# A change to a kernel

A Trainium2 kernel in raw Bass. Each change is traced through the code before it is run; then its result is given, and at the end why.

## The inputs

From the reference program:

~~~python
kernel_name = 'mk_xattn_ffn_d1_seqx_r2_65e051'
~~~

The reference program's inputs, by name, type and shape:

~~~text
x: float32 [32, 256, 512]
ctx_1024: float32 [32, 256, 512]
L0_xattn_Wt: float32 [256, 256]
L0_xattn_Wp: float32 [256, 256]
L0_xattn_Wg: float32 [256, 256]
L0_xattn_Wz: float32 [8, 32, 32]
L0_xattn_gamma: float32 [256]
L0_xattn_beta: float32 [256]
L0_ffn_w_gate: float32 [1408, 512]
L0_ffn_w_up: float32 [1408, 512]
L0_ffn_w_down: float32 [512, 1408]
~~~

## The kernel

This version passes the check below. Parts that the changes do not touch are left out, as marked.

~~~python
from contextlib import ExitStack
import concourse.bass as bass
from concourse import mybir
P = 128
F32 = mybir.dt.float32
F16 = mybir.dt.float16
F32R = mybir.dt.float32r
U32 = mybir.dt.uint32
ALU = mybir.AluOpType
ACT = mybir.ActivationFunctionType
AX_X = mybir.AxisListType.X
RMAX = bass.bass_isa.ReduceOp.max
BLK = 16
# ... lines 14 to 21 left out
QS = 2.0 ** 10
def at_least(eng, sem, n):
    if isinstance(n, int) and n <= 0:
        return
    eng.wait_ge(sem, n)
# ... lines 27 to 29 left out
def build(nc, x, ctx_in, Wt, Wp, Wg, Wz, gamma, beta, w_gate, w_up, w_down, out):
    NB, C, D = x.shape
    H = w_gate.shape[0]
    G = Wz.shape[0]
    CG = C // G
    HT = C // P
    NT = NB * HT
    KD = D // P
    KH = H // P
    GROUPS = 4
    GW = H // GROUPS
    XB, HB = D // BLK, H // BLK
    SETS = [(0, 4), (4, 4), (8, 3)]
    assert HT == 2 and KD == 4 and KH == 11 and GW <= 512 and GW % BLK == 0 and CG == 32
    WCOLS = KD * H
    WCH = WCOLS // H
    HALF = WCOLS // 2
    PARTS = ((0, 0), (0, 1), (1, 0))
    with ExitStack() as stack:
        def sb(name, shape, dt=F32):
            return stack.enter_context(nc.sbuf_tensor(name, shape, dt))
        def psum(name, shape, dt=F32):
            return stack.enter_context(nc.psum_tensor(name, shape, dt))
        def sem(name):
            return stack.enter_context(nc.semaphore(name))
        pairs = psum("pairs", [P, 2, 2, 512])
        tbank = psum("tbank", [P, 2, 4, P])
# ... lines 57 to 62 stand in the diff
        snap_minus = sb("snap_minus", [P, 1])
        gb = sb("gb", [P, 2, HT])
        early = sb("early", [P, 2 * GW + 2 * D])
        w_nat = early[:, 0:3 * HT * C].rearrange("p (n h c) -> p n h c", n=3, h=HT)
        wz_bd = sb("wz_bd", [P, HT, P])
# ... lines 68 to 74 stand in the diff
        w_max = sb("w_max", [P, 3, 2])
        w_pow = sb("w_pow", [P, 3, 2])
        w_unit = sb("w_unit", [P, 3])
        x_in = sb("x_in", [P, HT, D])
        c_in = sb("c_in", [P, HT, D])
        xc = sb("xc", [P, HT, D])
        q = sb("q", [P, HT, D])
        q_parts = [sb(f"q_{part}", [P, HT, D], F32R) for part in ("hi", "lo")]
        c_parts = [sb(f"c_{part}", [P, HT, D], F32R) for part in ("hi", "lo")]
# ... lines 84 to 86 left out
        p_sb = sb("p_sb", [P, D])
# ... lines 88 to 103 left out
        xT = [[sb(f"xT{s}_{part}", [P, KD, P], F16) for part in ("hi", "lo")] for s in range(2)]
        silu = early[:, 0:2 * GW].rearrange("p (a b) -> p a b", a=2)
        h = sb("h", [P, H])
        hm = sb("hm", [P, H])
        hq = sb("hq", [P, H])
        h_amax = sb("h_amax", [P, HB])
        h_scale = sb("h_scale", [P, HB])
        h_rinv = sb("h_rinv", [P, HB])
        h_unit = sb("h_unit", [P, HB])
        h_row = sb("h_row", [P, 2])
        h_pow = sb("h_pow", [P, 2])
        o_unit = sb("o_unit", [P, 2])
# ... lines 116 to 122 stand in the diff
        diag_zeroed = sem("diag_zeroed")
        vectors_loaded = sem("vectors_loaded")
# ... lines 125 to 130 stand in the diff
        w_rowmax_done = sem("w_rowmax_done")
        w_allmax_done = sem("w_allmax_done")
        w_scale_done = sem("w_scale_done")
        w_rinv_done = sem("w_rinv_done")
        w_small = sem("w_small")
        w_unit_done = sem("w_unit_done")
        w_y_done = sem("w_y_done")
        w_exp_done = sem("w_exp_done")
        w_snap_done = sem("w_snap_done")
        w_t_done = sem("w_t_done")
        w_r_done = sem("w_r_done")
# ... lines 142 to 147 stand in the diff
        ln1_stats = sem("ln1_stats")
        ln1_mean = sem("ln1_mean")
# ... lines 150 to 161 left out
        p_copied = sem("p_copied")
        u_copied = sem("u_copied")
        pg_summed = sem("pg_summed")
# ... lines 165 to 190 left out
        x_lo_done = sem("x_lo_done")
# ... lines 192 to 216 left out
        c_dram = ctx_in.rearrange("b (h p) d -> b p h d", p=P)
# ... lines 218 to 222 left out
        def over_block(ap):
            n = ap.shape[1]
            return ap.unsqueeze(2).to_broadcast([P, n, BLK])
        weight_sets = []
        for m in range(3):
            if m < 2:
                for r in range(KH):
                    cols = [r * D + k * P for k in range(KD)]
                    weight_sets.append((m, cols, (cols[-1] + P - 1) // H,
                                        [w1[m][part][:, :, r * P:(r + 1) * P] for part in range(2)]))
            else:
                for r in range(KD):
                    for k0, nk in SETS:
# ... lines 236 to 247 stand in the diff
            def load_x(b):
                at_least(sp, q_norm, HT * b)
                at_least(sp, xc_ready, HT * b)
                sp.dma_start(x_in[:], x_dram[b]).then_inc(x_loaded, 16)
            def load_ctx(b):
                at_least(sp, c_ready, HT * b)
                at_least(sp, xc_ready, HT * b)
# ... lines 255 to 261 stand in the diff
                else:
                    r, rest = divmod(HALF, D)
                    whole = dst[:, 0:r * D] if n == 0 else dst[:, rest:]
                    part = dst[:, r * D:] if n == 0 else dst[:, 0:rest]
                    sp.dma_start(whole.rearrange("p (r k) -> p r k", k=D),
                                 raw_dram[m][:, n * (r + 1):n * (r + 1) + r, :]).then_inc(raw_loaded[f], 16)
                    sp.dma_start(part, raw_dram[m][:, r, n * rest:(n + 1) * rest]).then_inc(raw_loaded[f], 16)
            def store(j, s):
# ... lines 270 to 293 stand in the diff
                    j = HT * i + s
                    if ahead and s == 0:
                        load_x(i + 2)
                    if ahead and s == 1:
                        load_ctx(i + 2)
                    if not isinstance(j, int) or j > 0:
                        store(j - 1, 1 - s)
            body(0)
            with sp.Fori(1, NB - 2) as i:
# ... lines 303 to 305 left out
            store(NT - 1, 1)
            for s in range(2):
# ... lines 308 to 314 stand in the diff
                    if n == 1:
                        pe.wait_ge(c_ready, (t - s) + HT)
# ... lines 317 to 323 stand in the diff
                                           start=(k == 0 and wpart == 0 and part == 0), stop=(k == HT - 1 and wpart == 1))
                    mm.then_inc(done, 1)
            def group_means(t):
                pe.wait_ge(u_copied, t + 1)
                pe.wait_ge(pg_summed, t + 1)
                pe.wait_ge(rowst_ready, t + 1)
                pe.matmul(ubank[:, 0:3], gmean[:, :], rowst[:, :], start=True, stop=True).then_inc(grp_done, 1)
            def group_spread(t):
                pe.wait_ge(sq_steps, 2 * t + 2)
                pe.wait_ge(grp_copied, t + 1)
                pe.matmul(ubank[:, 4:5], gmean[:, :], att[:, 1:2], start=True, stop=True).then_inc(spread_done, 1)
            def turn_x(t, bank):
                pe.wait_ge(xq_ready, t + 1)
                for k in range(KD):
                    mm = pe.transpose(bank[:, k * P:(k + 1) * P], xq[:, k * P:(k + 1) * P], ident[:, :])
                mm.then_inc(x_turned, 1)
            def turn_h(j, r):
                pe.wait_ge(hq_ready, 3 * j + r + 1)
                k0, nk = SETS[r]
                for k in range(nk):
                    mm = pe.transpose(tbank[:, (r + 1) % 2, k, :], hq[:, (k0 + k) * P:(k0 + k + 1) * P], ident[:, :])
                mm.then_inc(h_turned, 1)
            def hidden(j, s, c):
                pair = (s + 1 + c) % 2
                for k in range(KD):
                    for part, wpart in PARTS:
                        for n in range(2):
                            mm = pe.matmul(pairs[:, pair, n, 0:GW], xT[s][part][:, k, :],
                                           w1[n][wpart][:, k, c * GW:(c + 1) * GW],
                                           start=(k == 0 and part == 0 and wpart == 0), stop=(k == KD - 1 and part == 1))
                mm.then_inc(gu_done, 1)
            def output(j):
                at_least(pe, o_ready, j)
                for r, (k0, nk) in enumerate(SETS):
                    pe.wait_ge(h_lo_done, 3 * j + r + 1)
                    for k in range(k0, k0 + nk):
                        for part, wpart in PARTS:
# ... lines 361 to 366 stand in the diff
                for k in range(HT):
                    for s in range(HT):
                        mm = pe.transpose(tbank[:, n, k * HT + s, :], w_nat[:, 1 + n, s, k * P:(k + 1) * P], ident[:, :])
                mm.then_inc(attw_in_psum, 1)
            pe.wait_ge(diag_loaded, 16 * G)
            for s in range(HT):
                mm = pe.transpose(obank[:, s * P:(s + 1) * P], wz_bd[:, s, :], ident[:, :])
            mm.then_inc(attw_in_psum, 1)
            pe.wait_ge(attw_copied, 3)
            pe.wait_ge(attw_split, 1)
            for k in range(HT):
                for s in range(HT):
                    mm = pe.matmul(tbank[:, 0, k * HT + s, :], w_nat[:, 0, s, k * P:(k + 1) * P], wzT[:, s, :],
                                   start=True, stop=True)
# ... lines 381 to 402 stand in the diff
                    j = HT * i + s
# ... lines 404 to 410 stand in the diff
                            pe.wait_ge(pg_summed, j + 3)
# ... lines 412 to 417 stand in the diff
                            turn_h(j - 1, c - 1)
                        if c == 1 and more:
                            group_means(j + 2)
                        if c == 2 and more:
                            group_spread(j + 2)
# ... lines 423 to 428 stand in the diff
            with pe.Fori(1, NB - 2) as i:
                body(i)
# ... lines 431 to 433 left out
                pe.wait_ge(h_lo_done, 3 * (NT - 1) + max(r - 1, 0))
                turn_h(NT - 1, r)
# ... lines 436 to 445 stand in the diff
                at_least(act, v_ready, t)
                nc.scalar.copy(u_sb[:, :], ubank[:, :]).then_inc(u_copied, 1)
            def affine(t):
                act.wait_ge(aff_steps, 8 * t + 8)
                at_least(act, x1_ready, t)
                nc.scalar.activation(v_sb[:, :], u_sb[:, :], ACT.Identity, bias=att[:, 10:11],
                                     scale=att[:, 8:9]).then_inc(v_ready, 1)
            def split_hi(dst, bank, n, turned, count, done):
                act.wait_ge(turned, count)
                nc.scalar.copy(dst, tbank[:, bank, 0:n, :]).then_inc(done, 1)
            def ctx_hi(b):
                act.wait_ge(c_loaded, 16 * b + 16)
                at_least(act, u_done, HT * b)
                nc.scalar.copy(c_parts[0][:, :, :], c_in[:, :, :]).then_inc(c_hi_done, 1)
            def q_hi(b):
                act.wait_ge(q_norm, HT * b + HT)
                at_least(act, p_done, HT * b)
                nc.scalar.copy(q_parts[0][:, :, :], q[:, :, :]).then_inc(q_hi_done, 1)
# ... lines 464 to 469 stand in the diff
                               obank[:, 0:HT * P] if n == 2 else src.rearrange("p a b -> p (a b)")).then_inc(attw_copied, 1)
                if n == 1:
                    ctx_hi(0)
            q_hi(0)
            act.wait_ge(consts_made, 1)
# ... lines 475 to 486 stand in the diff
                if n == 5:
                    snap(xm[:, :], x_exp_done, 1, x_snap_done)
                if n == 7:
                    act.wait_ge(x_turned, 1)
                    nc.scalar.copy(xT[0][0][:, :, :].rearrange("p k n -> p (k n)"), obank[:, :]).then_inc(x_hi_done, 1)
# ... lines 492 to 494 left out
            def body(i):
                ahead = not isinstance(i, int) or i + 2 < NB
                more = not isinstance(i, int) or i + 1 < NB
                for s in range(HT):
                    j = HT * i + s
                    first = isinstance(j, int) and j == 0
                    if more:
                        copy_p(j + 2, s)
                    if not first:
# ... lines 504 to 506 left out
                    if ahead and s == 1:
                        ctx_hi(i + 2)
# ... lines 509 to 516 stand in the diff
                            k0, nk = SETS[c - 1]
                            split_hi(hT[0][:, k0:k0 + nk, :], c % 2, nk, h_turned, 3 * (j - 1) + c, h_hi_done)
# ... lines 519 to 522 left out
                    if more or s == 0:
                        split_hi(xT[1 - s][0][:, :, :], 0, KD, x_turned, j + 2, x_hi_done)
# ... lines 525 to 533 left out
        def _(dve):
            def to_y(y, src, rinv, done):
                nc.vector.scalar_tensor_tensor(out=blocks(y), in0=blocks(src), scalar=SNAP_BELOW, in1=over_block(rinv),
                                               op0=ALU.mult, op1=ALU.mult).then_inc(done, 1)
            def power(m, y, done):
                nc.vector.tensor_scalar(m.bitcast(U32), y.bitcast(U32), EXPONENT, None, ALU.bitwise_and).then_inc(done, 1)
# ... lines 540 to 544 left out
            def to_q(q_out, y, scale, factor, done):
                nc.vector.scalar_tensor_tensor(out=blocks(q_out), in0=blocks(y), scalar=-factor, in1=over_block(scale),
                                               op0=ALU.mult, op1=ALU.mult).then_inc(done, 1)
            def block_max(dst, src, done):
                nc.vector.tensor_reduce(dst, blocks(src), AX_X, ALU.max, apply_absolute_value=True).then_inc(done, 1)
            def fp4_scale(dst, amax, done):
                nc.vector.tensor_scalar(dst, amax, SIXTH, TINY, ALU.mult, ALU.max).then_inc(done, 1)
            def split_lo(dst, hi, bank, n, hi_done, count, done):
                dve.wait_ge(hi_done, count)
                nc.vector.tensor_tensor(dst, tbank[:, bank, 0:n, :], hi, ALU.subtract).then_inc(done, 1)
            def ln1(b):
                dve.wait_ge(x_loaded, 16 * b + 16)
                for s in range(HT):
                    nc.vector.bn_stats(ln1_st[:, s, :], x_in[:, s, :]).then_inc(ln1_stats, 16 // HT)
                for s in range(HT):
                    wait_apart(dve, vectors_loaded, ln1_stats, 16 * b + 16)
                    nc.vector.bn_aggr(ln1_mv[:, s, :], ln1_st[:, s, :]).then_inc(ln1_mean, 1)
            def normalise1(b):
                dve.wait_ge(ln1_rstd, b + 1)
                at_least(dve, q_ready, HT * b)
# ... lines 565 to 576 stand in the diff
                nc.vector.bn_stats(u_st[:, :], u_sb[:, :]).then_inc(u_stats, 1)
            def u_mean(t):
                wait_apart(dve, vectors_loaded, u_stats, t + 1)
                nc.vector.bn_aggr(rowst[:, 1:3], u_st[:, :]).then_inc(rowst_ready, 1)
            def copy_group(t):
                dve.wait_ge(grp_done, t + 1)
                at_least(dve, aff_steps, 8 * t)
                nc.vector.tensor_copy(grp[:, :], ubank[:, 0:3]).then_inc(grp_copied, 1)
            def variance(t):
                dve.wait_ge(spread_done, t + 1)
                dve.wait_ge(aff_steps, 8 * t + 2)
                nc.vector.scalar_tensor_tensor(out=att[:, 11:12], in0=ubank[:, 4:5], scalar=grp[:, 2:3], in1=att[:, 3:4],
                                               op0=ALU.add, op1=ALU.mult).then_inc(w_ready, 1)
# ... lines 590 to 594 left out
            def x1_moments(t):
                wait_apart(dve, vectors_loaded, x1_ready, t + 1)
                nc.vector.bn_stats(ln2_st[:, :], x1[:, t % 4, :]).then_inc(ln2_stats, 1)
            def x1_mean(t):
                wait_apart(dve, vectors_loaded, ln2_stats, t + 1)
                nc.vector.bn_aggr(ln2_mv[:, :], ln2_st[:, :]).then_inc(ln2_mean, 1)
            def normalise2(t):
                dve.wait_ge(ln2_rstd, t + 1)
                at_least(dve, xq_ready, t)
                nc.vector.tensor_scalar(xn[:, :], x1[:, t % 4, :], ln2_mv[:, 0:1], ln2_rs[:, 1:2],
                                        ALU.subtract, ALU.mult).then_inc(xn_ready, 1)
# ... lines 606 to 638 left out
            def h_units(j, s):
# ... lines 640 to 643 left out
                nc.vector.tensor_scalar(o_unit[:, s:s + 1], h_pow[:, 0:1], w_unit[:, 2:3], None,
                                        ALU.mult).then_inc(o_unit_done, 1)
                dve.wait_ge(h_inv_done, j + 1)
                nc.vector.tensor_scalar(h_unit[:, :], h_scale[:, :], h_pow[:, 1:2], QS, ALU.mult,
                                        ALU.mult).then_inc(h_unit_done, 1)
# ... lines 649 to 660 left out
            def h_finish(j):
                dve.wait_ge(h_r_done, j + 1)
                dve.wait_ge(h_unit_done, j + 1)
                for r, (k0, nk) in enumerate(SETS):
                    at_least(dve, h_turned, 3 * (j - 1) + r + 1)
                    a, b = k0 * P, (k0 + nk) * P
# ... lines 667 to 672 stand in the diff
                                               scalar=w_unit[:, 1:2], in1=silu[:, c % 2, :], op0=ALU.mult,
                                               op1=ALU.mult).then_inc(h_done, 1)
            def emit(j, s, written):
                dve.wait_ge(o_done, j + 1)
                dve.wait_ge(o_unit_done, j + 1)
                at_least(dve, o_written[s], written)
                nc.vector.scalar_tensor_tensor(out=o_sb[:, s, :], in0=obank[:, :], scalar=o_unit[:, s:s + 1],
# ... lines 680 to 685 stand in the diff
                        dve.wait_ge(raw_loaded[f], 16 if m == 2 else 32)
                    block_max(w_rinv[:, n * HB:(n + 1) * HB], staged(m, n * H, H), w_amax_done)
                dve.wait_ge(w_amax_done, WCH * m + WCH)
                fp4_scale(w_scale[m % 2][:, :], w_rinv[:, :], w_scale_done)
                dve.wait_ge(w_scale_done, m + 1)
                nc.vector.tensor_reduce(w_max[:, m, 0:1], w_scale[m % 2][:, :], AX_X, ALU.max).then_inc(w_rowmax_done, 1)
                nc.vector.reciprocal(w_rinv[:, :], w_scale[m % 2][:, :]).then_inc(w_rinv_done, 1)
                dve.wait_ge(w_rinv_done, m + 1)
            def weight_unit(m):
                dve.wait_ge(w_allmax_done, m + 1)
                power(w_pow[:, m, 0:1], w_max[:, m, 1:2], w_small)
                dve.wait_ge(w_small, 3 * m + 1)
                nc.vector.reciprocal(w_pow[:, m, 1:2], w_pow[:, m, 0:1]).then_inc(w_small, 1)
# ... lines 699 to 732 stand in the diff
                if 1 <= n <= 3 * WCH:
# ... lines 734 to 742 stand in the diff
                    dve.wait_ge(x_hi_done, 1)
                    nc.vector.tensor_tensor(xT[0][1][:, :, :].rearrange("p k n -> p (k n)"), obank[:, :],
                                            xT[0][0][:, :, :].rearrange("p k n -> p (k n)"),
                                            ALU.subtract).then_inc(x_lo_done, 1)
# ... lines 747 to 755 stand in the diff
                        copy_group(t)
                    if step == 2:
                        variance(t)
                    if step == 3:
# ... lines 760 to 770 stand in the diff
                    weight_scales((n + 1) // WCH)
            def body(i):
                more = not isinstance(i, int) or i + 1 < NB
                ahead = not isinstance(i, int) or i + 2 < NB
                for s in range(HT):
                    j = HT * i + s
                    t = j + 2
                    first = isinstance(j, int) and j == 0
                    quant_x = more or s == 0
                    if more:
                        sum_pg(t, s)
                    if not first:
# ... lines 783 to 844 left out
        def _(pool):
            nc.gpsimd.memset(wz_bd[:], 0.0).then_inc(diag_zeroed, 1)
            nc.gpsimd.memset(ident[:], 0.0).then_inc(ident_made, 1)
            pool.wait_ge(ident_made, 1)
            nc.gpsimd.affine_select(out=ident[:], in_=ident[:], compare_op=ALU.not_equal, fill=1.0, base=0,
                                    pattern=[[-1, P]], channel_multiplier=1).then_inc(ident_made, 1)
            nc.gpsimd.memset(minus_half[:], -0.5).then_inc(ident_made, 1)
            nc.gpsimd.memset(snap_minus[:], -SNAP).then_inc(ident_made, 1)
            nc.gpsimd.memset(eps_col[:], EPS).then_inc(ident_made, 1)
            nc.gpsimd.memset(gmean[:], 0.0).then_inc(ident_made, 1)
            pool.wait_ge(ident_made, 6)
# ... lines 856 to 860 left out
            pool.wait_ge(vectors_loaded, 32)
            def inverse_root(dst, var_eps, n, count, eps_done, done):
                pool.wait_ge(eps_done, count)
                nc.gpsimd.tensor_tensor(dst, var_eps, minus_half[:, 0:n], ALU.pow).then_inc(done, 1)
            def ln1(b):
                pool.wait_ge(ln1_mean, HT * b + HT)
                nc.gpsimd.tensor_tensor(ln1_rs[:, :, 0], ln1_mv[:, :, 1], eps_col[:, :], ALU.add).then_inc(ln1_eps, 1)
                at_least(pool, q_norm, HT * b)
                inverse_root(ln1_rs[:, :, 1], ln1_rs[:, :, 0], HT, b + 1, ln1_eps, ln1_rstd)
            def add_ctx(b):
                pool.wait_ge(x_loaded, 16 * b + 16)
                pool.wait_ge(c_loaded, 16 * b + 16)
                at_least(pool, x1_ready, HT * b)
                for s in range(HT):
                    nc.gpsimd.tensor_tensor(xc[:, s, :], x_in[:, s, :], c_in[:, s, :], ALU.add).then_inc(xc_ready, 1)
            def ctx_lo(b):
                pool.wait_ge(c_hi_done, b + 1)
                for s in range(HT):
                    nc.gpsimd.tensor_tensor(c_parts[1][:, s, :], c_in[:, s, :], c_parts[0][:, s, :].bitcast(F32),
                                            ALU.subtract).then_inc(c_ready, 1)
            def q_lo(b):
                pool.wait_ge(q_hi_done, b + 1)
                for s in range(HT):
                    nc.gpsimd.tensor_tensor(q_parts[1][:, s, :], q[:, s, :], q_parts[0][:, s, :].bitcast(F32),
                                            ALU.subtract).then_inc(q_ready, 1)
            def columns(t, s):
                pool.wait_ge(grp_copied, t + 1)
                at_least(pool, w_ready, t)
                at_least(pool, v_ready, t)
                nc.gpsimd.tensor_tensor(att[:, 0:1], rowst[:, 1:2], grp[:, 1:2], ALU.subtract).then_inc(sq_steps, 1)
                nc.gpsimd.tensor_scalar(att[:, 2:3], grp[:, 0:1], SCALE * CG, None, ALU.mult).then_inc(aff_steps, 1)
                pool.wait_ge(sq_steps, 2 * t + 1)
                nc.gpsimd.tensor_tensor(att[:, 1:2], att[:, 0:1], att[:, 0:1], ALU.mult).then_inc(sq_steps, 1)
                pool.wait_ge(aff_steps, 8 * t + 1)
                nc.gpsimd.tensor_tensor(att[:, 3:4], att[:, 2:3], att[:, 2:3], ALU.mult).then_inc(aff_steps, 1)
                nc.gpsimd.tensor_tensor(att[:, 4:5], att[:, 2:3], gb[:, 0, s:s + 1], ALU.mult).then_inc(aff_steps, 1)
            def columns_affine(t, s):
                pool.wait_ge(w_ready, t + 1)
                nc.gpsimd.tensor_tensor(att[:, 5:6], att[:, 11:12], eps_col[:, 0:1], ALU.add).then_inc(aff_steps, 1)
                pool.wait_ge(aff_steps, 8 * t + 4)
                nc.gpsimd.tensor_tensor(att[:, 6:7], att[:, 5:6], minus_half[:, 0:1], ALU.pow).then_inc(aff_steps, 1)
                pool.wait_ge(aff_steps, 8 * t + 5)
                nc.gpsimd.tensor_tensor(att[:, 8:9], att[:, 4:5], att[:, 6:7], ALU.mult).then_inc(aff_steps, 1)
                pool.wait_ge(aff_steps, 8 * t + 6)
                nc.gpsimd.tensor_tensor(att[:, 9:10], grp[:, 1:2], att[:, 8:9], ALU.mult).then_inc(aff_steps, 1)
                pool.wait_ge(aff_steps, 8 * t + 7)
                nc.gpsimd.tensor_tensor(att[:, 10:11], gb[:, 1, s:s + 1], att[:, 9:10], ALU.subtract).then_inc(aff_steps, 1)
            def root2(t):
                pool.wait_ge(ln2_mean, t + 1)
                nc.gpsimd.tensor_tensor(ln2_rs[:, 0:1], ln2_mv[:, 1:2], eps_col[:, 0:1], ALU.add).then_inc(ln2_eps, 1)
                inverse_root(ln2_rs[:, 1:2], ln2_rs[:, 0:1], 1, t + 1, ln2_eps, ln2_rstd)
# ... lines 912 to 934 stand in the diff
                    t = HT * i + s + 2
                    if ahead and s == 1:
                        ctx_lo(i + 2)
                        q_lo(i + 2)
                    columns(t, s)
                    columns_affine(t, s)
                    root2(t)
                    if ahead and s == 0:
                        ln1(i + 2)
                    if ahead and s == 1:
                        add_ctx(i + 2)
# ... lines 946 to 966 left out
~~~

## The check

Each version is built for the chip and then run in the instruction-level simulator with its race detector on. The run must end, and the outputs must be finite and agree with the reference within bounds. A version can fail by a data race, a semaphore race, a deadlock, NaN or inf, wrong values, a read of memory that it has not written, or a refusal by the build. The simulator fills memory that was never written with NaN and refuses most reads of bytes that still belong to an earlier tile.

## Change 1, to the kernel above

~~~diff
--- before.py
+++ after.py
@@ -57,6 +57,7 @@
         obank = psum("obank", [P, D])
         ubank = psum("ubank", [P, D])
         ident = sb("ident", [P, P])
+        minus_ident = sb("minus_ident", [P, P], F16)
         gmean = sb("gmean", [P, P])
         minus_half = sb("minus_half", [P, 2])
         eps_col = sb("eps_col", [P, 2])
@@ -68,7 +69,9 @@
         wzT = sb("wzT", [P, HT, P])
         wpT, wgT, wuT = ([sb(f"{n}_{part}", [P, HT, C], F32R) for part in ("hi", "lo")] for n in ("wpT", "wgT", "wuT"))
         w1 = [[sb(f"w_{n}_{part}", [P, KD, H], F16) for part in ("hi", "lo")] for n in ("gate", "up")]
-        w2 = [sb(f"w_down_{part}", [P, KH, D], F16) for part in ("hi", "lo")]
+        w2_parts = sb("w2_parts", [P, 2, KH, D], F16)
+        w2 = [w2_parts[:, part] for part in range(2)]
+        up_staged = w2_parts[:].rearrange("p a k n -> p (a k n)").bitcast(F32)
         raw = sb("raw", [P, 3, HALF])
         w_rinv = sb("w_rinv", [P, WCOLS // BLK])
         w_scale = [sb(f"w_scale{n}", [P, WCOLS // BLK]) for n in range(2)]
@@ -116,7 +119,7 @@
         hT_parts = sb("hT_parts", [P, 2, KH, P], F16)
         hT = [hT_parts[:, part] for part in range(2)]
         o_sb = early[:, 2 * GW:].rearrange("p (a b) -> p a b", a=2)
-        wy = (h[:, :], hq[:, :])
+        wy = (early[:, 0:H], h[:, :], hq[:, :])
         wm = (hm[:, :], hT_parts[:].rearrange("p a k n -> p (a k n)").bitcast(F32))
         consts_made = sem("consts_made")
         ident_made = sem("ident_made")
@@ -125,6 +128,7 @@
         attw_loaded = sem("attw_loaded")
         diag_loaded = sem("diag_loaded")
         raw_loaded = [sem(f"raw_loaded{f}") for f in range(6)]
+        minus_made = sem("minus_made")
         attw_in_psum = sem("attw_in_psum")
         attw_copied = sem("attw_copied")
         w_amax_done = sem("w_amax_done")
@@ -142,6 +146,7 @@
         w_q_done = sem("w_q_done")
         w_turned = sem("w_turned")
         w_hi_done = sem("w_hi_done")
+        w_rest_done = sem("w_rest_done")
         w_lo_done = sem("w_lo_done")
         x_loaded = sem("x_loaded")
         c_loaded = sem("c_loaded")
@@ -236,12 +241,18 @@
                         cols = [r * H + (k0 + k) * P for k in range(nk)]
                         weight_sets.append((m, cols, r,
                                             [w2[part][:, k0:k0 + nk, r * P:(r + 1) * P] for part in range(2)]))
-        sets_of_half = [sum(1 for m, cols, *_ in weight_sets if m * WCOLS + cols[0] < (f + 1) * HALF) for f in range(3)]
+        sets_of_half = sum(1 for m, cols, *_ in weight_sets if m * WCOLS + cols[0] < HALF)
+        def staged_half(f):
+            return up_staged[:, (f - 2) * HALF:(f - 1) * HALF] if f in (2, 3) else raw[:, (0, 1, 0, 0, 2, 0)[f], :]
         def staged(m, col, width):
-            return raw[:, (2 * m + col // HALF) % 3, col % HALF:col % HALF + width]
+            return staged_half(2 * m + col // HALF)[:, col % HALF:col % HALF + width]
         def sets_of_chunk(n):
             return [(k, m, cols, dst) for k, (m, cols, chunk, dst) in enumerate(weight_sets) if WCH * m + chunk == n]
-        PHASES = 3 * WCH + 2
+        PHASES = 3 * WCH + 1
+        FINAL = sets_of_chunk(3 * WCH - 1)
+        assert len(FINAL) == 3
+        def rest_bank(k):
+            return obank if k >= FINAL[0][0] else pairs[:, 1, k % 2, :]
         block = stack.enter_context(nc.Block())
         @block.sync
         def _(sp):
@@ -255,7 +266,7 @@
                 sp.dma_start(c_in[:], c_dram[b]).then_inc(c_loaded, 16)
             def load_raw(f):
                 m, n = divmod(f, 2)
-                dst = raw[:, f % 3, :]
+                dst = staged_half(f)
                 if m == 2:
                     sp.dma_start(dst.rearrange("p (r k) -> p r k", k=H),
                                  raw_dram[m][:, 2 * n:2 * n + 2, :]).then_inc(raw_loaded[f], 16)
@@ -270,24 +281,14 @@
                 sp.wait_ge(o_ready, j + 1)
                 sp.dma_start(o_dram[j], o_sb[:, s, :]).then_inc(o_written[s], 16)
             load_x(0)
-            load_ctx(0)
-            for n, w in enumerate((Wt, Wp, Wg)):
-                sp.dma_start(w_nat[:, n], w.rearrange("(h p) c -> p h c", p=P)).then_inc(attw_loaded, 16)
-            with nc.allow_non_contiguous_dma("512 numbers"):
-                for n, w in enumerate((gamma, beta)):
-                    sp.dma_start(gb[:, n, :], w.rearrange("(h p) -> p h", p=P)).then_inc(vectors_loaded, 16)
-            load_raw(0)
-            load_raw(1)
-            sp.wait_ge(diag_zeroed, 1)
-            for g in range(G):
-                r = (g % (P // CG)) * CG
-                sp.dma_start(wz_bd[r:r + CG, g // (P // CG), r:r + CG], Wz[g]).then_inc(diag_loaded, 16)
-            load_raw(2)
+            for f in range(2):
+                load_raw(f)
+            for f in range(2, 5):
+                load_raw(f)
             load_x(1)
             load_ctx(1)
-            for f in range(3, 6):
-                sp.wait_ge(w_turned, sets_of_half[f - 3])
-                load_raw(f)
+            sp.wait_ge(w_rest_done, sets_of_half)
+            load_raw(5)
             def body(i):
                 ahead = not isinstance(i, int) or i + 2 < NB
                 for s in range(HT):
@@ -308,7 +309,7 @@
                 sp.wait_ge(o_written[s], 16 * (NT // 2))
         @block.tensor
         def _(pe):
-            def scores(t, s):
+            def scores(t, s, pair):
                 pe.wait_ge(q_ready, (t - s) + HT)
                 for n, (wT, src, done) in enumerate(((wpT, q_parts, p_done), (wgT, c_parts, g_done),
                                                      (wuT, c_parts, u_done))):
@@ -317,7 +318,7 @@
                     if n == 2:
                         at_least(pe, u_copied, t)
                         at_least(pe, w_ready, t)
-                    dst = ubank[:, :] if n == 2 else pairs[:, s, n, :]
+                    dst = ubank[:, :] if n == 2 else pairs[:, pair, n, :]
                     for k in range(HT):
                         for wpart, part in PARTS:
                             mm = pe.matmul(dst, wT[wpart][:, k, s * P:(s + 1) * P], src[part][:, k, :],
@@ -361,6 +362,24 @@
                             mm = pe.matmul(obank[:, :], hT[part][:, k, :], w2[wpart][:, k, :],
                                            start=(k == 0 and part == 0 and wpart == 0), stop=(k == KH - 1 and part == 1))
                 mm.then_inc(o_done, 1)
+            def turn_weights(weight_set):
+                k, m, cols, _ = weight_set
+                pe.wait_ge(w_q_done, WCH * m + weight_sets[k][2] + 1)
+                at_least(pe, w_hi_done, k - 1)
+                for c, col in enumerate(cols):
+                    mm = pe.transpose(tbank[:, k % 2, c, :], staged(m, col, P), ident[:, :])
+                mm.then_inc(w_turned, 1)
+            def turn_weights_again(weight_set):
+                k, m, cols, _ = weight_set
+                at_least(pe, w_lo_done, k if weight_set in FINAL else k - 1)
+                for c, col in enumerate(cols):
+                    pe.matmul(rest_bank(k)[:, c * P:(c + 1) * P], staged(m, col, P), ident[:, :],
+                              start=(c == 0), stop=False)
+            def rest_of_weights(weight_set):
+                k, _, cols, dst = weight_set
+                pe.wait_ge(w_hi_done, k + 1)
+                pe.matmul(rest_bank(k)[:, 0:len(cols) * P].rearrange("p (c n) -> p c n", n=P), minus_ident[:, :], dst[0],
+                          start=False, stop=True).then_inc(w_rest_done, 1)
             pe.wait_ge(ident_made, 2)
             pe.wait_ge(attw_loaded, 48)
             for n in range(2):
@@ -381,22 +400,25 @@
             mm.then_inc(attw_in_psum, 1)
             pe.wait_ge(attw_split, 3)
             pe.wait_ge(consts_made, 1)
+            pe.wait_ge(minus_made, 1)
             for n in range(PHASES):
-                for k, m, cols, _ in sets_of_chunk(n - 2):
-                    pe.wait_ge(w_q_done, n - 1)
-                    at_least(pe, w_lo_done, k - 1)
-                    for c, col in enumerate(cols):
-                        mm = pe.transpose(tbank[:, k % 2, c, :], staged(m, col, P), ident[:, :])
-                    mm.then_inc(w_turned, 1)
-                t, step = divmod(n, 6)
-                if step == 0 and t < HT:
-                    scores(t, t)
+                sets = sets_of_chunk(n - 2)
+                for one, before in zip(sets + [None], [None] + sets):
+                    if one:
+                        turn_weights(one)
+                    if before:
+                        rest_of_weights(before)
+                    if one:
+                        turn_weights_again(one)
+                t, step = divmod(n - 1, 6)
+                if step == 0 and 0 <= t < HT:
+                    at_least(pe, pg_summed, t)
+                    scores(t, t, 0)
                     group_means(t)
                 if step == 1 and t < HT:
                     group_spread(t)
                 if n == 7:
                     turn_x(0, obank)
-            pe.wait_ge(w_lo_done, len(weight_sets))
             def body(i):
                 more = not isinstance(i, int) or i + 1 < NB
                 for s in range(HT):
@@ -404,7 +426,9 @@
                     first = isinstance(j, int) and j == 0
                     if more:
                         at_least(pe, h_done, GROUPS * (j - 1) + 3)
-                        scores(j + 2, s)
+                        if first:
+                            pe.wait_ge(pg_summed, 2)
+                        scores(j + 2, s, s)
                     pe.wait_ge(x_lo_done, j + 1)
                     for c in range(GROUPS):
                         if c == 1 and more:
@@ -412,6 +436,13 @@
                         else:
                             at_least(pe, h_done, GROUPS * j + (c - 1 if c else 0))
                         hidden(j, s, c)
+                        if first:
+                            a, b, last = FINAL
+                            for step, one in (((turn_weights, a), (turn_weights, b), (turn_weights_again, a)),
+                                              ((rest_of_weights, a),),
+                                              ((turn_weights, last), (turn_weights_again, b), (rest_of_weights, b)),
+                                              ((turn_weights_again, last), (rest_of_weights, last)))[c]:
+                                step(one)
                         if c > 0 and not first:
                             if c != 2:
                                 at_least(pe, h_lo_done, 3 * (j - 1) + (c - 2 if c == 3 else 0))
@@ -423,6 +454,8 @@
                     if not first:
                         output(j - 1)
                     if more or s == 0:
+                        if first:
+                            pe.wait_ge(w_lo_done, len(weight_sets))
                         at_least(pe, h_lo_done, 3 * (j - 1) + 2)
                         turn_x(j + 1, tbank[:, 0].rearrange("p k n -> p (k n)"))
             body(0)
@@ -436,10 +469,10 @@
             output(NT - 1)
         @block.scalar
         def _(act):
-            def copy_p(t, s):
+            def copy_p(t, pair):
                 act.wait_ge(p_done, t + 1)
                 at_least(act, pg_summed, t)
-                nc.scalar.copy(p_sb[:, :], pairs[:, s, 0, :]).then_inc(p_copied, 1)
+                nc.scalar.copy(p_sb[:, :], pairs[:, pair, 0, :]).then_inc(p_copied, 1)
             def copy_u(t):
                 act.wait_ge(u_done, t + 1)
                 at_least(act, u_stats, t)
@@ -464,6 +497,26 @@
             def snap(buf, exp_done, count, done):
                 act.wait_ge(exp_done, count)
                 nc.scalar.activation(buf, buf, ACT.Relu, bias=snap_minus[:, :], scale=SNAP).then_inc(done, 1)
+            def weights_hi(weight_set):
+                k, _, cols, dst = weight_set
+                split_hi(dst[0], k % 2, len(cols), w_turned, k + 1, w_hi_done)
+            def weights_lo(weight_set):
+                k, _, cols, dst = weight_set
+                act.wait_ge(w_rest_done, k + 1)
+                nc.scalar.copy(dst[1], rest_bank(k)[:, 0:len(cols) * P].rearrange("p (c n) -> p c n",
+                                                                                 n=P)).then_inc(w_lo_done, 1)
+            for n, w in enumerate((Wt, Wp, Wg)):
+                act.dma_start(w_nat[:, n], w.rearrange("(h p) c -> p h c", p=P)).then_inc(attw_loaded, 16)
+            act.dma_start(c_in[:], c_dram[0]).then_inc(c_loaded, 16)
+            act.wait_ge(diag_zeroed, 1)
+            for g in range(G):
+                r = (g % (P // CG)) * CG
+                act.dma_start(wz_bd[r:r + CG, g // (P // CG), r:r + CG], Wz[g]).then_inc(diag_loaded, 16)
+            with nc.allow_non_contiguous_dma("512 numbers"):
+                for n, w in enumerate((gamma, beta)):
+                    act.dma_start(gb[:, n, :], w.rearrange("(h p) -> p h", p=P)).then_inc(vectors_loaded, 16)
+            act.wait_ge(ident_made, 2)
+            nc.scalar.activation(minus_ident[:, :], ident[:, :], ACT.Identity, scale=-1.0).then_inc(minus_made, 1)
             for n, (dst, src) in enumerate(((wpT[0], tbank[:, 0]), (wgT[0], tbank[:, 1]), (wzT, obank), (wuT[0], tbank[:, 0]))):
                 act.wait_ge(attw_in_psum, n + 1)
                 nc.scalar.copy(dst[:, :, :].rearrange("p a b -> p (a b)"),
@@ -475,12 +528,16 @@
             for n in range(PHASES):
                 if n < 3 * WCH:
                     snap(wm[n % 2], w_exp_done, n + 1, w_snap_done)
-                for k, m, cols, dst in sets_of_chunk(n - 2):
-                    split_hi(dst[0], k % 2, len(cols), w_turned, k + 1, w_hi_done)
-                t, step = divmod(n, 6)
-                if t < HT:
+                sets = sets_of_chunk(n - 2)
+                for one, before in zip(sets + [None], [None] + sets):
+                    if one:
+                        weights_hi(one)
+                    if before:
+                        weights_lo(before)
+                t, step = divmod(n - 1, 6)
+                if 0 <= t < HT:
                     if step == 0:
-                        copy_p(t, t)
+                        copy_p(t, 0)
                         copy_u(t)
                     if step == 2:
                         affine(t)
@@ -509,8 +566,15 @@
                     for c in range(GROUPS):
                         act.wait_ge(gu_done, GROUPS * j + c + 1)
                         at_least(act, h_done, GROUPS * j + c - 1)
+                        if first and c == 0:
+                            act.wait_ge(w_q_done, 3 * WCH)
                         nc.scalar.activation(silu[:, c % 2, :], pairs[:, (s + 1 + c) % 2, 0, 0:GW], ACT.Silu,
                                              scale=w_unit[:, 0:1]).then_inc(silu_done, 1)
+                        if first:
+                            for one in (FINAL[0:2], (), FINAL[2:], ())[c]:
+                                weights_hi(one)
+                            for one in ((), FINAL[0:1], FINAL[1:2], FINAL[2:])[c]:
+                                weights_lo(one)
                         if c == 0 and ahead and s == 1:
                             q_hi(i + 2)
                         if c > 0 and not first:
@@ -565,12 +629,12 @@
                 for s in range(HT):
                     nc.vector.tensor_scalar(q[:, s, :], x_in[:, s, :], ln1_mv[:, s, 0:1], ln1_rs[:, s, 1:2],
                                             ALU.subtract, ALU.mult).then_inc(q_norm, 1)
-            def sum_pg(t, s):
+            def sum_pg(t, pair):
                 at_least(dve, grp_done, t)
                 at_least(dve, sq_steps, 2 * t)
                 dve.wait_ge(p_copied, t + 1)
                 dve.wait_ge(g_done, t + 1)
-                nc.vector.scalar_tensor_tensor(out=p_sb[:, :], in0=pairs[:, s, 1, :], scalar=1.0, in1=p_sb[:, :],
+                nc.vector.scalar_tensor_tensor(out=p_sb[:, :], in0=pairs[:, pair, 1, :], scalar=1.0, in1=p_sb[:, :],
                                                op0=ALU.mult, op1=ALU.mult, accum_out=rowst[:, 0:1]).then_inc(pg_summed, 1)
             def u_moments(t):
                 dve.wait_ge(u_copied, t + 1)
@@ -667,6 +731,8 @@
                     to_q(hq[:, a:b], h[:, a:b], h_unit[:, a // BLK:b // BLK], 1.0, hq_ready)
             def gated(j, s, c):
                 dve.wait_ge(silu_done, GROUPS * j + c + 1)
+                if c == 0 and isinstance(j, int) and j == 0:
+                    dve.wait_ge(w_q_done, 3 * WCH)
                 if c == 0:
                     at_least(dve, hq_ready, 3 * j)
                 nc.vector.scalar_tensor_tensor(out=h[:, c * GW:(c + 1) * GW], in0=pairs[:, (s + 1 + c) % 2, 1, 0:GW],
@@ -680,6 +746,7 @@
                                                in1=x1[:, (j + 4) % 4, :], op0=ALU.mult, op1=ALU.add).then_inc(o_ready, 1)
             def weight_scales(m):
                 at_least(dve, w_y_done, WCH * m)
+                at_least(dve, w_q_done, WCH * (m - 1))
                 for n in range(WCH):
                     if n % 2 == 0:
                         f = 2 * m + n // 2
@@ -699,34 +766,33 @@
                 nc.vector.tensor_scalar(w_unit[:, m:m + 1], w_pow[:, m, 0:1], 1.0 / (QS * (QS if m == 2 else XS)), None,
                                         ALU.mult).then_inc(w_unit_done, 1)
                 dve.wait_ge(w_small, 3 * m + 2)
-                nc.vector.tensor_scalar(w_scale[m % 2][:, :], w_scale[m % 2][:, :], w_pow[:, m, 1:2], QS, ALU.mult,
+                nc.vector.tensor_scalar(w_scale[m % 2][:, :], w_scale[m % 2][:, :], w_pow[:, m, 1:2], -QS, ALU.mult,
                                         ALU.mult).then_inc(w_small, 1)
-                dve.wait_ge(w_small, 3 * m + 3)
             def weight_start(n):
                 m, c = divmod(n, WCH)
-                at_least(dve, w_q_done, n - 1)
-                to_y(wy[n % 2], staged(m, c * H, H), w_rinv[:, c * HB:(c + 1) * HB], w_y_done)
+                at_least(dve, w_q_done, n - 2)
+                at_least(dve, w_r_done, n - 1)
+                if n == 0:
+                    dve.wait_ge(attw_in_psum, 4)
+                to_y(wy[n % 3], staged(m, c * H, H), w_rinv[:, c * HB:(c + 1) * HB], w_y_done)
                 dve.wait_ge(w_y_done, n + 1)
-                power(wm[n % 2], wy[n % 2], w_exp_done)
+                power(wm[n % 2], wy[n % 3], w_exp_done)
             def weight_finish(n):
-                m, c = divmod(n, WCH)
-                y, mm = wy[n % 2], wm[n % 2]
+                y, mm = wy[n % 3], wm[n % 2]
                 dve.wait_ge(w_snap_done, n + 1)
                 snap_add(y, mm, w_t_done)
                 dve.wait_ge(w_t_done, n + 1)
                 snap_back(y, mm, w_r_done)
-                dve.wait_ge(w_r_done, n + 1)
-                to_q(staged(m, c * H, H), y, w_scale[m % 2][:, c * HB:(c + 1) * HB], 1.0, w_q_done)
             dve.wait_ge(vectors_loaded, 32)
             ln1(0)
             normalise1(0)
+            weight_scales(0)
             for n, (parts, count) in enumerate(((wpT, 1), (wgT, 2), (wuT, 4))):
                 dve.wait_ge(attw_copied, count)
                 nc.vector.tensor_tensor(parts[1][:, :, :].rearrange("p a b -> p (a b)"),
                                         tbank[:, n % 2].rearrange("p a b -> p (a b)"),
                                         parts[0][:, :, :].bitcast(F32).rearrange("p a b -> p (a b)"),
                                         ALU.subtract).then_inc(attw_split, 1)
-            weight_scales(0)
             for n in range(PHASES):
                 if n < 3 * WCH:
                     weight_start(n)
@@ -734,9 +800,7 @@
                     weight_finish(n - 1)
                 if n % WCH == 0 and n < 3 * WCH:
                     weight_unit(n // WCH)
-                for k, m, cols, dst in sets_of_chunk(n - 2):
-                    split_lo(dst[1], dst[0], k % 2, len(cols), w_hi_done, k + 1, w_lo_done)
-                t, step = divmod(n, 6)
+                t, step = divmod(n - 1, 6)
                 if n == 6:
                     x_finish(0)
                 if n == 8:
@@ -747,9 +811,9 @@
                     ln1(1)
                 if n == 9:
                     normalise1(1)
-                if t < HT:
+                if 0 <= t < HT:
                     if step == 0:
-                        sum_pg(t, t)
+                        sum_pg(t, 0)
                         u_moments(t)
                         u_mean(t)
                     if step == 1:
@@ -760,11 +824,10 @@
                         residual(t, t)
                         x1_moments(t)
                         x1_mean(t)
-                if n == 4:
+                if n == 5:
                     normalise2(0)
                     x_first(0)
                     x_scales(0)
-                if n == 5:
                     x_y(0)
                     x_power(0)
                 if n % WCH == WCH - 1 and n + 1 < 3 * WCH:
@@ -912,23 +975,39 @@
             def all_max(m):
                 pool.wait_ge(w_rowmax_done, m + 1)
                 nc.gpsimd.partition_all_reduce(w_max[:, m, 1:2], w_max[:, m, 0:1], P, RMAX).then_inc(w_allmax_done, 1)
+            def weight_q(n):
+                m, c = divmod(n, WCH)
+                pool.wait_ge(w_small, 3 * m + 3)
+                pool.wait_ge(w_r_done, n + 1)
+                nc.gpsimd.tensor_tensor(staged(m, c * H, H).rearrange("p (b e) -> p b e", e=BLK),
+                                        wy[n % 3].rearrange("p (b e) -> p b e", e=BLK),
+                                        over_block(w_scale[m % 2][:, c * HB:(c + 1) * HB]),
+                                        ALU.mult).then_inc(w_q_done, 1)
             ln1(0)
             ctx_lo(0)
             q_lo(0)
-            add_ctx(0)
-            all_max(0)
-            columns(0, 0)
-            columns_affine(0, 0)
-            root2(0)
-            all_max(1)
-            columns(1, 1)
-            all_max(2)
-            ctx_lo(1)
-            ln1(1)
-            columns_affine(1, 1)
-            q_lo(1)
-            root2(1)
-            add_ctx(1)
+            for n in range(PHASES):
+                if n % WCH == 0 and n < 3 * WCH:
+                    all_max(n // WCH)
+                if n >= 1:
+                    weight_q(n - 1)
+                t, step = divmod(n - 1, 6)
+                if n == 1:
+                    add_ctx(0)
+                if n == 9:
+                    ctx_lo(1)
+                    ln1(1)
+                if 0 <= t < HT:
+                    if step == 1:
+                        columns(t, t)
+                    if step == 2:
+                        columns_affine(t, t)
+                    if step == 3:
+                        root2(t)
+                if n == 10:
+                    q_lo(1)
+                if n == 11:
+                    add_ctx(1)
             def body(i):
                 ahead = not isinstance(i, int) or i + 2 < NB
                 for s in range(HT):
~~~

### Trace

1. Hunks in order.
   - New `minus_ident` F16. `w2_parts` is viewed as `up_staged` F32. `wy` gets three buffers, with `early[:, 0:H]` first. New semaphores `minus_made` and `w_rest_done`.
   - `staged_half` remaps the halves. `PHASES` is 3*WCH+1, `FINAL` holds the last three sets, and `rest_bank` picks obank or `pairs[:, 1, k % 2]`.
   - SP loads are reordered. Small loads move to ACT.
   - `scores` takes a pair. `turn_weights`, `turn_weights_again` and `rest_of_weights` are new. The PE phase loop is redone and its closing `w_lo_done` wait is removed. FINAL work moves into body(0).
   - ACT gets `weights_hi` and `weights_lo`. DVE loses the weight `split_lo` and the weight `to_q`. Pool gets `weight_q` and a phase loop.

2. Sizes: D=512, H=1408, WCOLS=5632, HALF=2816, WCH=4, GW=352. `w2_parts` is 2*11*512*2 = 22528 bytes, which is 5632 F32, so halves 2 and 3 fit exactly. m=0 and m=1 have chunks of 2, 3, 3, 3 sets (k=0..10 and 11..21). m=2 has k=22..33, three per chunk, so FINAL is k=31, 32, 33. The phase loop ends at n=12 with chunk 10, k=28, 29, 30.

3. Is `up_staged` overwritten by w2 too early? The first w2 write is hi(22), behind `w_turned` >= 23. PE issues again(21) and rest(21) in the earlier phase, and matmuls complete in program order as the TensorE page states. The up data is therefore dead by then.

4. Is raw[0] reloaded too early? `sets_of_half` counts r*512 < 2816, giving 6. `w_rest_done` >= 6 follows again(5), the last read of columns 2560..2815. The Pool writes of chunks 0 and 1 precede it through `w_q_done`. Closed.

5. `wy[0]` over `w_nat`: `dve.wait_ge(attw_in_psum, 4)` covers the last attention-weight matmul. Reuse of `wy[n % 3]` needs q(n-3), and `at_least(dve, w_q_done, n - 2)` gives it. Reuse of `wm[n % 2]` needs snap_back(n-2), and `w_r_done` >= n-1 gives it. In body(0) silu and `h` wait for `w_q_done` 12, which frees `early`, `h` and `hq`.

6. Sign and scale: the old `to_q` multiplied by -1 and by scale*QS. Now the scale carries -QS and Pool multiplies once, after `w_small` >= 3m+3. `weight_scales(2)` rewrites `w_scale[0]` after `w_q_done` >= 4. Values agree.

7. Is the PSUM accumulation sound? again(k) has `start=(c == 0)`, which clears the whole bank's bits. Later columns have clear bits and overwrite, and all bits are then set. rest(k) with `start=False` adds -hi through `minus_ident`. No other group enters the same bank between them: in the phases the two groups alternate on k % 2, scores use pair 0, and for FINAL obank is used by one group at a time (`w_lo_done` >= k). The PSUM page supports this. Both operands of rest are F16, made after `minus_made` and `w_hi_done`.

8. tbank: turn(k) waits for `w_hi_done` >= k-1, so copy k-2 is finished. DVE no longer reads it there. `turn_x(1, tbank[:, 0])` follows `w_lo_done` 34. Good.

9. Do FINAL steps deadlock? c=0: turn 31, turn 32, again 31. ACT does silu 0, hi 31, hi 32. c=1: PE rest 31, ACT lo 31. c=2: turn 33 (needs hi 32), again 32 (lo 31), rest 32. ACT hi 33, lo 32. c=3: again 33 (lo 32), rest 33, ACT lo 33. No cycle appears. obank before again 31 is free through `x_lo_done` 1 and `w_lo_done` 31.

10. What of pair 1 when the phases hand over to body(0)? PE phase 12: turn 28, again 28, turn 29, rest 28, again 29 (`w_lo_done` >= 28), turn 30, rest 29, again 30 (`w_lo_done` >= 29), rest 30 (`w_hi_done` >= 31). k=29 lies in `pairs[:, 1, 1]` and k=30 in `pairs[:, 1, 0]`. ACT order: hi28, hi29, lo28, hi30, lo29, lo30. So `w_hi_done` 31 proves only that lo28 is past. lo29 and lo30 still have to read both banks of pair 1.

11. PE then enters body(0), with the old `pe.wait_ge(w_lo_done, len(weight_sets))` gone. scores(2, 0, 0) waits for `pg_summed` 2, `q_ready` 4, `c_ready` 4, `u_copied` 2 and `w_ready` 2. Then comes `x_lo_done` 1, and at c=0 `at_least(pe, h_done, 0)` returns with no wait. `hidden(0, 0, 0)` has pair (0+1+0)%2 = 1 and writes `pairs[:, 1, 0]` and `pairs[:, 1, 1]` with start=True.

12. Could one of those waits imply lo30 indirectly? `pg_summed`, `u_copied`, `w_ready` and `x_lo_done` come from phases 7 to 9. `q_ready` 4 comes from Pool's `q_lo(1)` at n=10, before `weight_q(10)` at n=11. turn(30) needs `weight_q(10)`, so nothing `q_lo(1)` waits on can follow lo30 without a cycle. The ACT line with `q_hi(1)` is left out, but this holds wherever it stands. `c_ready` is earlier still. The wait for `w_lo_done` 31 stands in `turn_weights_again(FINAL[0])`, which is issued only after hidden(0,0,0).

13. So PE writes to pair 1 are unordered with the ACT reads of lo29 and lo30. The scores matmuls in between take time but are no semaphore. The PSUM page makes a TensorE write beside a ScalarE read of one bank a collision.

14. Remaining places: the ACT-issued loads have their waits (`diag_zeroed`, `attw_loaded` 48, `vectors_loaded` 32, `c_loaded` 16). Pool's phase order meets DVE's at n=4 (`all_max(1)` after `weight_scales(1)`) and n=7 (`w_q_done` 4) without a cycle. Pool operands are all SBUF. SBUF growth is small beyond reuse.

15. Weighing: the one fault found is the missing order between `weights_lo` of k=29, 30 and `hidden(0, 0, 0)` on both banks of pair 1. It exists on every schedule as an unordered pair. Values would probably be right by timing, so the race detector should be the first to object. The forecast is a data race.

Verdict before the run: it fails with a data race (chance of passing: 10 in 100).

### Result

The version failed with a data race.

~~~text
PsumBankConflict: PSUM bank conflict (core 0): Activation READ(pairs) and the earlier PE WRITE(pairs) both use PSUM bank 2, partitions 0-31, and nothing orders them: the earlier instruction is PE instruction #350 and engine Activation is only synchronized with PE instructions through #331.
Prior Instruction I-632 :  PE Matmult wait:S[x_lo_done]>=1 out=[dt.float32@pairs_set+1024:[[2048, 128], [1, 352]]] in=[dt.float16@w_gate_hi_set:[[5632, 128], [1, 352]], dt.float16@xT0_hi_set:[[512, 128], [1, 128]]] start_tensor_calc=True stop_tensor_calc=False tile_size=(128, 128) tile_position=(0, 0) 
Current Instruction I-2363 : ACT TensorCopy wait:S[w_rest_done]>=31 out=[dt.float16@w2_parts_set+9984:[[11264, 128], [512, 3], [1, 128]]] in=[dt.float32@pairs_set+1024:[[2048, 128], [1, 384]]]  update:S[w_lo_done]++1
~~~

## Trying a fix

Steps 10 to 13 found this fault. Bank 2 at `pairs_set+1024` is `pairs[:, 1, 0]`: I-2363 is `weights_lo` of k=30, behind `w_rest_done` 31, and I-632 the first matmul of `hidden(0, 0, 0)`. PE must wait for `w_lo_done` 31, which covers k=29's bank too.

~~~diff
--- before.py
+++ after.py
@@ -436,4 +436,6 @@
                         else:
                             at_least(pe, h_done, GROUPS * j + (c - 1 if c else 0))
+                        if first and c == 0:
+                            pe.wait_ge(w_lo_done, FINAL[0][0])
                         hidden(j, s, c)
                         if first:
~~~

`FINAL[0][0]` is 31, so the count is reached once the copies of k=0 to 30 are complete, and both banks of pair 1 are then free. Those copies need only `rest_of_weights` calls that PE issued in phase 12, and ACT makes them before its own body(0), so no cycle arises. The later FINAL steps already wait for at least 31. The remaining risk is a second fault behind this one; the printed waits on obank, tbank and pair 0 show none. Chance of passing: 88 in 100.

The patched version passed the check.

The run confirms that the wait before `hidden(0, 0, 0)` removes the fault and causes no deadlock; the patched version was not run on a chip. It cures the fault and gives up only the overlap of that call, and of what PE issues behind it, with the last copies out of pair 1.

In the forecast, "need only `rest_of_weights` calls that PE issued in phase 12" is true of sets 28 to 30; earlier sets had theirs in earlier phases. "The later FINAL steps already wait for at least 31" is true only of the `turn_weights_again` calls: the others wait for other semaphores.

## Why change 1 failed

The rule comes from the message and from the PSUM page of the Trainium skill: two engines on one bank and quadrant need an order, and the chip does not arbitrate. If the accesses overlap, a chip raises an error and the read mostly returns wrong data. A PE write that comes first would also replace the low parts of the weights (not run).

Before the change, `pe.wait_ge(w_lo_done, len(weight_sets))` after the phase loop held PE back until all weight sets were split, and the weights were not read from pair 1 at all.

The trace in hindsight. The forecast before the run was right, by the real cause. Steps 10 to 13 decided it.

Step 9 is false in "turn 33 (needs hi 32)": `at_least(pe, w_hi_done, k - 1)` is a count of 32, met by set 31's copy. The absence of a cycle stands, and the patched version shows that the FINAL interleaving ends.

Step 15's "Values would probably be right by timing" was a guess: the message calls the PE write the earlier one. Step 12 set aside the left-out `q_hi(1)` line and argued around it soundly.

To carry over. When a change deletes a closing wait before a loop and gives a PSUM bank a new reader on another engine, check that the next writer of that bank waits, directly or through a chain of other waits, for the last read to complete. Where it waits on the reader's own semaphore, the count must include that last read, so where each read adds 1 it is at least the read's zero-based index plus one.
